# Semaphore counting offsets for the diagonal-block store hand-off in the feature phase and for the state-copy hand-off in the recurrence

A Trainium2 kernel in raw Bass, reviewed for correctness before it was run.

## The reference

~~~python
import numpy as np
import jax
import jax.numpy as jnp
def _softmax(x, axis=-1):
    return jax.nn.softmax(x, axis=axis)
def _gelu(x):
    return jax.nn.gelu(x, approximate=True)
def _silu(x):
    return jax.nn.silu(x)
def _sigmoid(x):
    return jax.nn.sigmoid(x)
def _layernorm(x, axis=-1, eps=1e-05):
    m = jnp.mean(x, axis=axis, keepdims=True)
    v = jnp.var(x, axis=axis, keepdims=True)
    return (x - m) / jnp.sqrt(v + eps)
def _scatter_add(tgt, idx, src, axis=0):
    return tgt.at[idx].add(src)
def _segment_sum(src, seg, n):
    return jax.ops.segment_sum(src, seg, n)
kernel_name = 'mk_audio_tower_d1_tok_audfeat256_r4_c56765'
def setup_inputs(seed: int=0):
    np.random.seed(seed)
    _w = jnp.asarray
    def _rec_inputs():
        import jax
        import jax.numpy as jnp
        _rk = jax.random.key(seed)
        x = -0.000392918 + 0.999932 * jax.random.normal(jax.random.fold_in(_rk, 1), (64, 750, 16), jnp.float32)
        return x
    x = _rec_inputs()
    def _L0_tok_setup():
        import jax, jax.numpy as jnp
        import numpy as np
        PATCH = 16
        STRIDE = 8
        EPS = 1e-05
        key = jax.random.key(seed)
        k1, k2, k3 = jax.random.split(key, 3)
        B, S, F, D = (128, 2048, 16, 64)
        in_dim = F * PATCH
        x = jax.random.normal(k1, (B, S, F), dtype=jnp.float32)
        bound = 1.0 / np.sqrt(in_dim)
        W = jax.random.uniform(k2, (D, in_dim), minval=-bound, maxval=bound, dtype=jnp.float32)
        b = jax.random.uniform(k3, (D,), minval=-bound, maxval=bound, dtype=jnp.float32)
        gamma = jnp.ones((D,), dtype=jnp.float32)
        beta = jnp.zeros((D,), dtype=jnp.float32)
        return {'x': x, 'W': W, 'b': b, 'gamma': gamma, 'beta': beta}
    _L0_tok_all = _L0_tok_setup()
    _L0_tok_in = {k: v for k, v in _L0_tok_all.items() if k in ('W', 'b', 'gamma', 'beta')}
    del _L0_tok_all
    def _L0_attn_setup():
        import jax, jax.numpy as jnp
        import numpy as np
        S, B, D, H, DH = (128, 32, 64, 8, 32)
        LN_EPS = 1e-05
        def elu_p1(x):
            return jax.nn.elu(x) + 1.0
        def sum_norm(x):
            return x / jnp.sum(x, axis=-1, keepdims=True)
        def layer_norm(x, g, b):
            mu = jnp.mean(x, axis=-1, keepdims=True)
            var = jnp.mean(jnp.square(x - mu), axis=-1, keepdims=True)
            return (x - mu) * jax.lax.rsqrt(var + LN_EPS) * g + b
        def _fast_rnn_forward(x, slow_W, out_W, ln_g, ln_b):
            slen, bsz, _ = x.shape
            o = layer_norm(x, ln_g, ln_b)
            qkv = jnp.einsum('sbd,ed->sbe', o, slow_W)
            qkv = qkv.reshape(slen, bsz, H, 5 * DH + 2)
            q, k, v, rk, rv, beta, rbeta = jnp.split(qkv, [DH, 2 * DH, 3 * DH, 4 * DH, 5 * DH, 5 * DH + 1], axis=-1)
            beta = jax.nn.sigmoid(beta)
            rbeta = jax.nn.sigmoid(rbeta)
            q = sum_norm(elu_p1(q))
            k = sum_norm(elu_p1(k))
            rk = jax.nn.softmax(rk, axis=-1)
            def ff_step(W, inp):
                qt, kt, vt, bt = inp
                v_old = jnp.einsum('bhij,bhj->bhi', W, kt)
                W = W + (bt * (vt - v_old))[..., :, None] * kt[..., None, :]
                z = jnp.einsum('bhij,bhj->bhi', W, qt)
                return (W, z)
            W0 = jnp.zeros((bsz, H, DH, DH), x.dtype)
            _, z = jax.lax.scan(ff_step, W0, (q, k, v, beta))
            def rec_step(carry, inp):
                R, h = carry
                zt, kt, vt, bt = inp
                q_rec = jax.nn.softmax(h, axis=-1)
                v_old = jnp.einsum('bhij,bhj->bhi', R, kt)
                R = R + (bt * (vt - v_old))[..., :, None] * kt[..., None, :]
                h = zt + jnp.einsum('bhij,bhj->bhi', R, q_rec)
                return ((R, h), h)
            R0 = jnp.zeros((bsz, H, DH, DH), x.dtype)
            h0 = jnp.zeros((bsz, H, DH), x.dtype)
            _, hs = jax.lax.scan(rec_step, (R0, h0), (z, rk, rv, rbeta))
            out = hs.reshape(slen, bsz, H * DH)
            out = jnp.einsum('sbe,de->sbd', out, out_W)
            return x + out
        key = jax.random.key(seed)
        k1, k2, k3 = jax.random.split(key, 3)
        x = jax.random.normal(k1, (S, B, D), jnp.float32)
        slow_W = jax.random.normal(k2, (H * (5 * DH + 2), D), jnp.float32) * 0.02
        out_W = jax.random.normal(k3, (D, H * DH), jnp.float32) * 0.02
        ln_g = jnp.ones((D,), jnp.float32)
        ln_b = jnp.zeros((D,), jnp.float32)
        return {'x': x, 'slow_W': slow_W, 'out_W': out_W, 'ln_g': ln_g, 'ln_b': ln_b}
    _L0_attn_all = _L0_attn_setup()
    _L0_attn_in = {k: v for k, v in _L0_attn_all.items() if k in ('slow_W', 'out_W', 'ln_g', 'ln_b')}
    del _L0_attn_all
    def _L0_ffn_setup():
        import jax, jax.numpy as jnp
        import numpy as np
        B, S, D, F, E, K = (8, 512, 64, 256, 8, 2)
        key = jax.random.key(seed)
        ks = jax.random.split(key, 10)
        s = 0.02
        return {'x': jax.random.normal(ks[0], (B, S, D), dtype=jnp.float32), 'Wr': jax.random.normal(ks[1], (D, E), dtype=jnp.float32) * s, 'W1s': jax.random.normal(ks[2], (D, F), dtype=jnp.float32) * s, 'b1s': jnp.zeros((F,), dtype=jnp.float32), 'W2s': jax.random.normal(ks[3], (F, D), dtype=jnp.float32) * s, 'b2s': jnp.zeros((D,), dtype=jnp.float32), 'W1p': jax.random.normal(ks[4], (E, D, F), dtype=jnp.float32) * s, 'b1p': jnp.zeros((E, F), dtype=jnp.float32), 'W2p': jax.random.normal(ks[5], (E, F, D), dtype=jnp.float32) * s, 'b2p': jnp.zeros((E, D), dtype=jnp.float32)}
    _L0_ffn_all = _L0_ffn_setup()
    _L0_ffn_in = {k: v for k, v in _L0_ffn_all.items() if k in ('Wr', 'W1s', 'b1s', 'W2s', 'b2s', 'W1p', 'b1p', 'W2p', 'b2p')}
    del _L0_ffn_all
    return {'x': x, 'L0_tok_W': _L0_tok_in['W'], 'L0_tok_b': _L0_tok_in['b'], 'L0_tok_gamma': _L0_tok_in['gamma'], 'L0_tok_beta': _L0_tok_in['beta'], 'L0_attn_slow_W': _L0_attn_in['slow_W'], 'L0_attn_out_W': _L0_attn_in['out_W'], 'L0_attn_ln_g': _L0_attn_in['ln_g'], 'L0_attn_ln_b': _L0_attn_in['ln_b'], 'L0_ffn_Wr': _L0_ffn_in['Wr'], 'L0_ffn_W1s': _L0_ffn_in['W1s'], 'L0_ffn_b1s': _L0_ffn_in['b1s'], 'L0_ffn_W2s': _L0_ffn_in['W2s'], 'L0_ffn_b2s': _L0_ffn_in['b2s'], 'L0_ffn_W1p': _L0_ffn_in['W1p'], 'L0_ffn_b1p': _L0_ffn_in['b1p'], 'L0_ffn_W2p': _L0_ffn_in['W2p'], 'L0_ffn_b2p': _L0_ffn_in['b2p']}
def reference(x, L0_tok_W, L0_tok_b, L0_tok_gamma, L0_tok_beta, L0_attn_slow_W, L0_attn_out_W, L0_attn_ln_g, L0_attn_ln_b, L0_ffn_Wr, L0_ffn_W1s, L0_ffn_b1s, L0_ffn_W2s, L0_ffn_b2s, L0_ffn_W1p, L0_ffn_b1p, L0_ffn_W2p, L0_ffn_b2p):
    import jax
    import jax.numpy as jnp
    def _L0_tok_ref(x, W, b, gamma, beta):
        import jax, jax.numpy as jnp
        import numpy as np
        PATCH = 16
        STRIDE = 8
        EPS = 1e-05
        B, S, F = x.shape
        starts = jnp.arange(0, S - PATCH + 1, STRIDE)
        idx = starts[:, None] + jnp.arange(PATCH)[None, :]
        patches = x[:, idx, :].reshape(B, idx.shape[0], PATCH * F)
        y = jnp.einsum('bpi,di->bpd', patches, W) + b
        mu = jnp.mean(y, axis=-1, keepdims=True)
        var = jnp.mean(jnp.square(y - mu), axis=-1, keepdims=True)
        return (y - mu) * jax.lax.rsqrt(var + EPS) * gamma + beta
    def _L0_attn_ref(x, slow_W, out_W, ln_g, ln_b):
        import jax, jax.numpy as jnp
        import numpy as np
        S, B, D, H, DH = (128, 32, 64, 8, 32)
        LN_EPS = 1e-05
        def elu_p1(x):
            return jax.nn.elu(x) + 1.0
        def sum_norm(x):
            return x / jnp.sum(x, axis=-1, keepdims=True)
        def layer_norm(x, g, b):
            mu = jnp.mean(x, axis=-1, keepdims=True)
            var = jnp.mean(jnp.square(x - mu), axis=-1, keepdims=True)
            return (x - mu) * jax.lax.rsqrt(var + LN_EPS) * g + b
        def _fast_rnn_forward(x, slow_W, out_W, ln_g, ln_b):
            slen, bsz, _ = x.shape
            o = layer_norm(x, ln_g, ln_b)
            qkv = jnp.einsum('sbd,ed->sbe', o, slow_W)
            qkv = qkv.reshape(slen, bsz, H, 5 * DH + 2)
            q, k, v, rk, rv, beta, rbeta = jnp.split(qkv, [DH, 2 * DH, 3 * DH, 4 * DH, 5 * DH, 5 * DH + 1], axis=-1)
            beta = jax.nn.sigmoid(beta)
            rbeta = jax.nn.sigmoid(rbeta)
            q = sum_norm(elu_p1(q))
            k = sum_norm(elu_p1(k))
            rk = jax.nn.softmax(rk, axis=-1)
            def ff_step(W, inp):
                qt, kt, vt, bt = inp
                v_old = jnp.einsum('bhij,bhj->bhi', W, kt)
                W = W + (bt * (vt - v_old))[..., :, None] * kt[..., None, :]
                z = jnp.einsum('bhij,bhj->bhi', W, qt)
                return (W, z)
            W0 = jnp.zeros((bsz, H, DH, DH), x.dtype)
            _, z = jax.lax.scan(ff_step, W0, (q, k, v, beta))
            def rec_step(carry, inp):
                R, h = carry
                zt, kt, vt, bt = inp
                q_rec = jax.nn.softmax(h, axis=-1)
                v_old = jnp.einsum('bhij,bhj->bhi', R, kt)
                R = R + (bt * (vt - v_old))[..., :, None] * kt[..., None, :]
                h = zt + jnp.einsum('bhij,bhj->bhi', R, q_rec)
                return ((R, h), h)
            R0 = jnp.zeros((bsz, H, DH, DH), x.dtype)
            h0 = jnp.zeros((bsz, H, DH), x.dtype)
            _, hs = jax.lax.scan(rec_step, (R0, h0), (z, rk, rv, rbeta))
            out = hs.reshape(slen, bsz, H * DH)
            out = jnp.einsum('sbe,de->sbd', out, out_W)
            return x + out
        return _fast_rnn_forward(x, slow_W, out_W, ln_g, ln_b)
    def _L0_ffn_ref(x, Wr, W1s, b1s, W2s, b2s, W1p, b1p, W2p, b2p):
        import jax, jax.numpy as jnp
        import numpy as np
        B, S, D, F, E, K = (8, 512, 64, 256, 8, 2)
        gelu = lambda t: jax.nn.gelu(t, approximate=False)
        shared = gelu(x @ W1s + b1s) @ W2s + b2s
        rw = jax.nn.softmax(x @ Wr, axis=-1)
        topw, topi = jax.lax.top_k(rw, K)
        topw = topw / jnp.sum(topw, axis=-1, keepdims=True)
        mask = jnp.sum(jax.nn.one_hot(topi, E, dtype=topw.dtype) * topw[..., None], axis=-2)
        h = gelu(jnp.einsum('bsd,edf->bsef', x, W1p) + b1p)
        priv = jnp.einsum('bsef,efd->bsed', h, W2p) + b2p
        routed = jnp.einsum('bsed,bse->bsd', priv, mask)
        return shared + routed
    h = _L0_tok_ref(x, L0_tok_W, L0_tok_b, L0_tok_gamma, L0_tok_beta)
    h = h + _L0_attn_ref(_layernorm(h, axis=-1), L0_attn_slow_W, L0_attn_out_W, L0_attn_ln_g, L0_attn_ln_b)
    h = h + _L0_ffn_ref(_layernorm(h, axis=-1), L0_ffn_Wr, L0_ffn_W1s, L0_ffn_b1s, L0_ffn_W2s, L0_ffn_b2s, L0_ffn_W1p, L0_ffn_b1p, L0_ffn_W2p, L0_ffn_b2p)
    return h
_drawn_inputs = setup_inputs
def setup_inputs(seed=0):
    import zlib
    import numpy as np
    out = dict(_drawn_inputs(seed))
    spreads = {'L0_tok_gamma': (1.0, 0.2),
     'L0_tok_beta': (0.0, 0.1),
     'L0_attn_ln_g': (1.0, 0.6),
     'L0_attn_ln_b': (0.0, 0.8),
     'L0_ffn_b1s': (0.0, 0.8),
     'L0_ffn_b2s': (0.0, 0.1),
     'L0_ffn_b1p': (0.0, 0.8),
     'L0_ffn_b2p': (0.0, 0.311)}
    factors = {'L0_attn_slow_W': 8.0,
     'L0_attn_out_W': 8.0,
     'L0_ffn_W1s': 4.33,
     'L0_ffn_W2s': 3.672,
     'L0_ffn_W1p': 6.176,
     'L0_ffn_W2p': 5.229}
    for name, (base, spread) in spreads.items():
        noise = np.random.default_rng([zlib.crc32(name.encode()), seed]).standard_normal(out[name].shape)
        drawn = base * np.exp(spread * noise) if base else spread * noise
        out[name] = jnp.asarray(drawn.astype(out[name].dtype))
    for name, factor in factors.items():
        out[name] = (out[name] * factor).astype(out[name].dtype)
    return out
~~~

## The kernel before

This version passed the check below.

Parts that the change does not touch are left out, as marked.

~~~python
from contextlib import ExitStack
import numpy as np
import concourse.bass as bass
from concourse import mybir
F32 = mybir.dt.float32
ALU = mybir.AluOpType
ACT = mybir.ActivationFunctionType
AX = mybir.AxisListType
S = 64
B = 92
DM = 64
H = 8
D = 32
HQ = H // 4
NT = B // 2
HD = H * D
NCH = B + 1
BLK = 16
NB = S // BLK
NP = 3 * HD + 2 * HD + 2 * H
EPS = 1e-5
E = 8
FC = 18
# ... lines 24 to 43 left out
def embed(nc, io, sb, res, oT):
    P2 = [(0, 24), (24, NT)]
    with ExitStack() as ctx:
        def tile(name, shape):
            return ctx.enter_context(nc.sbuf_tensor(name, shape, F32))
        def sem(name):
            return ctx.enter_context(nc.semaphore(name))
# ... lines 51 to 61 left out
        yP = ctx.enter_context(nc.psum_tensor("yP", [128, 6 * 512], F32))
        tP = ctx.enter_context(nc.psum_tensor("tP", [64, 2, 512], F32))
# ... lines 64 to 75 left out
        with nc.Block() as block:
# ... lines 77 to 104 left out
            def _(act):
# ... lines 106 to 109 left out
                for g in range((NT + 3) // 4):
                    w = min(4, NT - 4 * g) * 128
                    act.wait_ge(s_tr, g + 1)
                    nc.scalar.copy(oT[:, g * 512:g * 512 + w], tP[:, g % 2, 0:w]).then_inc(s_ev, 1)
            @block.gpsimd
            def _(pool):
                nc.gpsimd.memset(mhalf[:], -0.5).then_inc(s_half, 1)
                pool.wait_ge(s_half, 1)
                for ln in range(3):
                    for p, (a, b) in enumerate(P2):
                        pool.wait_ge(s_var, 2 * ln + p + 1)
                        nc.gpsimd.tensor_tensor(rstd[:, a:b], var[:, a:b], mhalf[:, a:b], ALU.pow).then_inc(s_rstd, 1)
            @block.vector
            def _(dve):
# ... lines 124 to 167 left out
def features(nc, io, sb, oT):
    OWN = 3
    with ExitStack() as ctx:
        def tile(name, shape):
            return ctx.enter_context(nc.sbuf_tensor(name, shape, F32))
        def sem(name):
            return ctx.enter_context(nc.semaphore(name))
        ident = sb["ident"]
        w = tile("slow_w", [DM, NP])
        ot = tile("o_tile", [DM, 2, 128])
        low = tile("min_qk", [128, 2 * HD])
        top = tile("max_rk", [128, H])
        feat = tile("feat", [128, 3 * HD])
        tot = tile("feat_sum", [128, 3 * H])
        rtot = tile("feat_rsum", [128, 3 * H])
        gate = tile("gate", [128, 2 * H])
        fn = tile("feat_n", [128, 2, 3 * HD])
        ft = tile("feat_t", [128, 2, 3 * HD])
        val = tile("val", [128, 2, 2 * HD + 2 * H])
        diag = tile("diag", [128, 2, 2, HD])
        pq = ctx.enter_context(nc.psum_tensor("proj", [128, 3, 512], F32))
        pt = ctx.enter_context(nc.psum_tensor("turned", [128, 512], F32))
        pg = ctx.enter_context(nc.psum_tensor("gram", [128, 4, 512], F32))
        s_w = sem("f_w")
        s_ot = sem("f_ot")
        s_proj = sem("f_proj")
        s_low = sem("f_low")
        s_exp = sem("f_exp")
        s_rk0 = sem("f_rk0")
        s_rk1 = sem("f_rk1")
        s_pqdve = sem("f_pqdve")
        s_pqact = sem("f_pqact")
        s_gate = sem("f_gate")
        s_gexp = sem("f_gexp")
        s_rs = sem("f_rs")
        s_fn = sem("f_fn")
        s_val = sem("f_val")
        s_tr = sem("f_tr")
        s_ft = sem("f_ft")
        s_alone = sem("f_alone")
        s_gr = sem("f_gr")
        s_dg = sem("f_dg")
        s_out = [[sem(f"f_out{p}{j}") for j in range(3)] for p in range(2)]
        s_dve = sem("f_dve")
        with nc.Block() as block:
            @block.sync
            def _(sp):
                sp.dma_start(w[:], io["slow_w"]).then_inc(s_w, 16)
                def body(n, p):
                    sp.wait_ge(s_ft, 2 * n + 2)
                    sp.dma_start(io["feat"][n], ft[:, p, :]).then_inc(s_out[p][0], 16)
                    for g in range(HQ):
                        src = ft[:, p, (4 + g) * 128:(5 + g) * 128].rearrange("p (b a s) -> p a b s", b=2, a=2)
                        dst = io["rk"][:, g].rearrange("p a (n b s) -> p n a b s", b=2, s=S // 2)
                        for half in range(2):
                            sp.dma_start(dst[:, n, half], src[:, half]).then_inc(s_out[p][0], 16)
                    sp.wait_ge(s_val, n + 1)
                    sp.dma_start(io["val"][n], val[:, p, :]).then_inc(s_out[p][1], 16)
                    sp.wait_ge(s_dg, n + 1)
                    for y in range(2):
                        sp.dma_start(io["diag"][y][n], diag[:, p, y, :]).then_inc(s_out[p][2], 16)
                over_tiles(sp, body)
                for p in range(2):
                    sp.wait_ge(s_out[p][0], 80 * (NT // 2))
                    sp.wait_ge(s_out[p][1], 16 * (NT // 2))
                    sp.wait_ge(s_out[p][2], 32 * (NT // 2))
            def stored(eng, n, p, which, per=16):
                if isinstance(n, int):
                    if n < 2:
                        return
                    eng.wait_ge(s_out[p][which], per * (n // 2))
                else:
                    eng.wait_ge(s_out[p][which], (n - p) * (per // 2))
            def after(eng, sem_, v):
                if not isinstance(v, int) or v > 0:
                    eng.wait_ge(sem_, v)
            @block.gpsimd
            def _(pool):
                def body(n, p):
                    after(pool, s_proj, n - 1)
                    nc.gpsimd.tensor_copy(ot[:, p, :], oT[:, bass.ts(n, 128)]).then_inc(s_ot, 1)
                    pool.wait_ge(s_rs, n + 1)
                    after(pool, s_tr, 2 * n - 2)
                    f3 = feat[:].rearrange("p (g d) -> p g d", d=D)
                    nc.gpsimd.tensor_tensor(fn[:, p, :].rearrange("p (g d) -> p g d", d=D), f3,
                                            bc(rtot[:], 2, D), ALU.mult).then_inc(s_fn, 1)
                over_tiles(pool, body)
            @block.tensor
            def _(pe):
                def project(n, p):
                    pe.wait_ge(s_ot, n + 1)
                    after(pe, s_pqdve, n)
                    after(pe, s_pqact, n)
                    nc.tensor.matmul(pq[:, 0, :], ot[:, p, :], w[:, 0:512], start=True, stop=True)
                    nc.tensor.matmul(pq[:, 1, 0:HD + 2 * H], ot[:, p, :], w[:, 2 * HD:3 * HD + 2 * H], start=True,
                                     stop=True)
                    nc.tensor.matmul(pq[:, 2, :], ot[:, p, :], w[:, 3 * HD + 2 * H:NP], start=True,
                                     stop=True).then_inc(s_proj, 1)
                def grams(n, p):
                    pe.wait_ge(s_fn, n + 1)
                    after(pe, s_ft, 2 * n)
                    after(pe, s_dg, n)
                    for j in range(4):
                        last = nc.tensor.transpose(pt[:, j * 128:(j + 1) * 128],
                                                   fn[:, p, j * 128:(j + 1) * 128], ident[:])
                    last.then_inc(s_tr, 1)
                    for j in range(2):
                        last = nc.tensor.transpose(pg[:, j, 256:384], fn[:, p, (4 + j) * 128:(5 + j) * 128], ident[:])
                    last.then_inc(s_tr, 1)
                    pe.wait_ge(s_ft, 2 * n + 2)
                    nc.tensor.sem_inc(s_alone, 1)
                    for y in range(2):
                        for g in range(HQ):
                            c = (2 + 2 * y + g) * 128
                            for tb in range(4):
                                for h4 in range(4):
                                    q = slice(32 * h4, 32 * h4 + 32)
                                    cc = c + 32 * tb
                                    o = (y * HQ + g) * 32
                                    last = nc.tensor.matmul(pg[32 * tb:32 * tb + 32, h4, o:o + 32],
                                                            ft[q, p, cc:cc + 32], ft[q, p, cc:cc + 32],
                                                            start=True, stop=True)
                    last.then_inc(s_gr, 1)
                pe.wait_ge(s_w, 16)
                project(0, 0)
                def body(n, p):
                    if isinstance(n, int) and n == NT - 1:
                        grams(n, p)
                        return
                    project(n + 1, 1 - p)
                    grams(n, p)
                over_tiles(pe, body)
            @block.scalar
            def _(act):
                def body(n, p):
                    act.wait_ge(s_proj, n + 1)
                    stored(act, n, p, 1)
                    nc.scalar.copy(val[:, p, 0:2 * HD], pq[:, 2, :]).then_inc(s_pqact, 1)
                    act.wait_ge(s_low, n + 1)
                    nc.scalar.activation(low[:], low[:], ACT.Exp).then_inc(s_exp, 1)
                    act.wait_ge(s_gate, n + 1)
                    nc.scalar.activation(gate[:], gate[:], ACT.Exp, scale=-1.0).then_inc(s_gexp, 1)
                    act.wait_ge(s_rk0, n + 1)
                    nc.scalar.activation(feat[:, 2 * HD:3 * HD], feat[:, 2 * HD:3 * HD], ACT.Exp).then_inc(s_rk1, 1)
                    act.wait_ge(s_tr, 2 * n + 1)
                    stored(act, n, p, 0, 80)
                    nc.scalar.copy(ft[:, p, 0:512], pt[:]).then_inc(s_ft, 1)
                    act.wait_ge(s_tr, 2 * n + 2)
                    nc.scalar.copy(ft[:, p, 512:768].rearrange("p (a b) -> p a b", a=2),
                                   pg[:, 0:2, 256:384]).then_inc(s_ft, 1)
                over_tiles(act, body)
            @block.vector
            def _(dve):
                def scale_diag(n, p):
                    dve.wait_ge(s_gr, n + 1)
                    stored(dve, n, p, 2, 32)
                    for y in range(2):
                        for g in range(HQ):
                            o = (y * HQ + g) * 32
                            b4 = val[:, p, 2 * HD + y * H + 4 * g:2 * HD + y * H + 4 * g + 4]
                            last = nc.vector.tensor_tensor(
                                diag[:, p, y, g * 128:(g + 1) * 128].rearrange("p (h s) -> p h s", s=32),
                                pg[:, :, o:o + 32], bc(b4, 2, 32), ALU.mult)
                    last.then_inc(s_dg, 1)
                def body(n, p):
                    f3 = feat[:].rearrange("p (g d) -> p g d", d=D)
                    dve.wait_ge(s_proj, n + 1)
                    after(dve, s_exp, n)
                    nc.vector.tensor_scalar(low[:], pq[:, 0, :], 0.0, None, ALU.min).then_inc(s_low, 1)
                    r3 = pq[:, 1, 0:HD].rearrange("p (g d) -> p g d", d=D)
                    nc.vector.tensor_reduce(top[:], r3, AX.X, ALU.max).then_inc(s_dve, 1)
                    nc.vector.tensor_copy(gate[:], pq[:, 1, HD:HD + 2 * H]).then_inc(s_gate, 1)
                    after(dve, s_fn, n)
                    dve.wait_ge(s_dve, OWN * n + 1)
                    nc.vector.tensor_tensor(f3[:, 2 * H:3 * H, :], r3, bc(top[:], 2, D),
                                            ALU.subtract).then_inc(s_rk0, 1)
                    dve.wait_ge(s_exp, n + 1)
                    nc.vector.scalar_tensor_tensor(out=feat[:, 0:2 * HD], in0=pq[:, 0, :], scalar=0.0, in1=low[:],
                                                   op0=ALU.max, op1=ALU.add).then_inc(s_pqdve, 1)
                    dve.wait_ge(s_gexp, n + 1)
                    nc.vector.tensor_scalar(gate[:], gate[:], 1.0, None, ALU.add).then_inc(s_dve, 1)
                    dve.wait_ge(s_rk1, n + 1)
                    dve.wait_ge(s_pqdve, n + 1)
                    nc.vector.tensor_reduce(tot[:], f3, AX.X, ALU.add).then_inc(s_dve, 1)
                    dve.wait_ge(s_dve, OWN * n + 2)
                    dve.wait_ge(s_pqact, n + 1)
                    stored(dve, n, p, 1)
                    nc.vector.reciprocal(val[:, p, 2 * HD:2 * HD + 2 * H], gate[:]).then_inc(s_val, 1)
                    dve.wait_ge(s_dve, OWN * n + 3)
                    nc.vector.reciprocal(rtot[:], tot[:]).then_inc(s_rs, 1)
                    if not (isinstance(n, int) and n == 0):
                        scale_diag(n - 1, 1 - p)
                over_tiles(dve, body)
                scale_diag(NT - 1, (NT - 1) % 2)
def inverses(nc, io):
    with ExitStack() as ctx:
        def tile(name, shape):
            return ctx.enter_context(nc.sbuf_tensor(name, shape, F32))
        def sem(name):
            return ctx.enter_context(nc.semaphore(name))
        HS = S // 2
# ... lines 369 to 373 left out
        s_done = sem("i_done")
        s_out = sem("i_out")
        s_dve = sem("i_dve")
        parts = [(y, half) for y in range(2) for half in range(2)]
        with nc.Block() as block:
            @block.sync
            def _(sp):
                for k, (y, half) in enumerate(parts):
# ... lines 382 to 385 left out
                    if k >= 1:
# ... lines 387 to 389 left out
                        sp.dma_start(dst[:, hh * HS:(hh + 1) * HS, :],
                                     tt[:, yy, hh * HS:(hh + 1) * HS, :]).then_inc(s_out, 16)
                yy, hh = parts[-1]
                sp.wait_ge(s_done, len(parts))
                dst = io["tinv"][yy][:].rearrange("n (b t) c -> (n b) t c", b=2)
                sp.dma_start(dst[:, hh * HS:(hh + 1) * HS, :],
                             tt[:, yy, hh * HS:(hh + 1) * HS, :]).then_inc(s_out, 16)
                sp.wait_ge(s_out, 16 * len(parts))
            @block.gpsimd
            def _(pool):
                nc.gpsimd.memset(tt[:], 0.0).then_inc(s_init, 1)
                pool.wait_ge(s_init, 1)
                for x in range(BLK):
                    diag = tt[:].rearrange("p y (k x) (h t) -> p (y k) x h t", x=BLK, t=BLK)[:, :, x, :, x]
                    last = nc.gpsimd.memset(diag, 1.0)
                last.then_inc(s_init, 1)
            @block.vector
            def _(dve):
                own = Chain(s_dve)
                dve.wait_ge(s_init, 2)
                for k, (y, half) in enumerate(parts):
# ... lines 411 to 427 left out
                    dve.wait_ge(s_dve, own.n)
                    nc.vector.sem_inc(s_done, 1)
def solve(nc, io):
    with ExitStack() as ctx:
        def tile(name, shape):
            return ctx.enter_context(nc.sbuf_tensor(name, shape, F32))
        def sem(name):
            return ctx.enter_context(nc.semaphore(name))
        ROUNDS = NB - 1
# ... lines 437 to 446 left out
        pg = ctx.enter_context(nc.psum_tensor("s_gram", [128, 4, 512], F32))
        pu = ctx.enter_context(nc.psum_tensor("s_pu", [128, 2, 512], F32))
        pr = ctx.enter_context(nc.psum_tensor("s_pr", [128, 2, 512], F32))
# ... lines 450 to 463 left out
        def after(eng, sem_, v):
            if not isinstance(v, int) or v > 0:
                eng.wait_ge(sem_, v)
        def loaded(eng, n, p):
            if isinstance(n, int):
                eng.wait_ge(s_in[p], 64 * (n // 2 + 1))
            else:
                eng.wait_ge(s_in[p], (n - p) * 32 + 64)
        def stored(eng, sems, n, p):
            if isinstance(n, int):
                if n >= 2:
                    eng.wait_ge(sems[p], 16 * (n // 2))
            else:
                eng.wait_ge(sems[p], (n - p) * 8)
        with nc.Block() as block:
            @block.sync
            def _(sp):
# ... lines 481 to 498 left out
                def body(n, p):
                    if not (isinstance(n, int) and n < 2):
                        load(n, p)
                        store(n - 2, p)
# ... lines 503 to 505 left out
                for p in range(2):
                    sp.wait_ge(s_uout[p], 16 * (NT // 2))
                    sp.wait_ge(s_zout[p], 16 * (NT // 2))
            @block.gpsimd
            def _(pool):
                pool.wait_ge(s_c, 32)
                def body(n, p):
                    loaded(pool, n, p)
                    for y in range(2):
                        c3 = tc[:, p, y, :].rearrange("p (h t) -> p h t", t=BLK)
                        gates = val[:, p, 2 * HD + y * H:2 * HD + (y + 1) * H]
                        nc.gpsimd.tensor_tensor(c3, c3, bc(gates, 2, BLK), ALU.mult).then_inc(s_tb, 1)
                    for y in range(2):
                        after(pool, s_pu[y], (ROUNDS + 1) * (n - 1))
                        pool.wait_ge(s_tb, 2 * n + y + 1)
                        c3 = tc[:, p, y, :].rearrange("p (h t) -> p h t", t=BLK)
                        nc.gpsimd.tensor_tensor(tx[p][:, y].rearrange("p h (k t) -> p h k t", t=BLK),
                                                bc(c3, 2, 8), bc(bc(own_blk[:], 1, H), 3, BLK),
                                                ALU.mult).then_inc(s_tx, 1)
# ... lines 525 to 585 left out
            def _(act):
                def body(n, p):
                    for k in range(ROUNDS + 1):
                        for y in range(2):
                            act.wait_ge(s_pu[y], (ROUNDS + 1) * n + k + 1)
                            if k == 0:
                                if y == 1:
                                    stored(act, s_uout, n, p)
                                after(act, s_pz, n - 1)
                            nc.scalar.copy(u[:, p, y, :], pu[:, y, 0:HD]).then_inc(s_u[y], 1)
                    act.wait_ge(s_pz, n + 1)
                    stored(act, s_zout, n, p)
                    nc.scalar.copy(zo[:, p, :], pr[:, 0, 0:HQ * 128]).then_inc(s_z, 1)
                over_tiles(act, body)
# ... lines 600 to 606 left out
                                            bc(bc(m, 1, HQ), 1, 4), ALU.mult).then_inc(s_gm, 1)
                def residual(n, p, y, k):
                    dve.wait_ge(s_pr[y], ROUNDS * n + k + 1)
                    nc.vector.tensor_tensor(r[:, y, :], val[:, p, y * HD:(y + 1) * HD], pr[:, y, 0:HD],
                                            ALU.subtract).then_inc(s_r[y], 1)
                def body(n, p):
                    loaded(dve, n, p)
                    after(dve, s_pz, n - 1)
                    after(dve, s_pr[1], ROUNDS * (n - 1))
                    mask(n, p, 0)
                    mask(n, p, 1)
                    for k in range(ROUNDS):
                        for y in range(2):
                            residual(n, p, y, k)
                        if k == 0:
                            mask(n, p, 2)
                over_tiles(dve, body)
def recur(nc, io, hs):
    STREAMS = [(0, 48), (48, B - 48)]
    W = 96
    HALF = S // 2
    with ExitStack() as ctx:
        def tile(name, shape):
            return ctx.enter_context(nc.sbuf_tensor(name, shape, F32))
        def sem(name):
            return ctx.enter_context(nc.semaphore(name))
        def sems(name):
            return [sem(f"r_{name}{i}") for i in range(2)]
        rk = tile("r_rk", [128, HQ, 2, B * HALF])
        u = tile("r_u", [128, 2, B // 4, HD])
        see = tile("r_see", [128, HALF, 16])
        q = [tile(f"r_q{i}", [128, W, 4]) for i in range(2)]
        am = [tile(f"r_am{i}", [128, 2, W, 4]) for i in range(2)]
        hc = [tile(f"r_h{i}", [128, W]) for i in range(2)]
        ht = [tile(f"r_ht{i}", [128, 3, D]) for i in range(2)]
        et = [tile(f"r_et{i}", [128, 3, D]) for i in range(2)]
        st = [tile(f"r_st{i}", [128, 3, 4]) for i in range(2)]
        pa = [ctx.enter_context(nc.psum_tensor(f"r_pa{i}", [128, 2, 512], F32)) for i in range(2)]
        ph = [ctx.enter_context(nc.psum_tensor(f"r_ph{i}", [128, 512], F32)) for i in range(2)]
        s_rk, s_u, s_z, s_see, s_q0 = ([sem(f"r_in_{k}{half}") for half in range(2)] for k in
                                       ("rk", "u", "z", "see", "q0"))
        s_pad = sem("r_pad")
        s_q = sems("q")
        s_a = sems("a")
        s_am = sems("am")
        s_rq = sems("rq")
        s_h = sems("h")
        s_hs = sems("hs")
        s_ht = sems("ht")
        s_mx = sems("mx")
        s_sub = sems("sub")
        s_exp = sems("exp")
        s_sum = sems("sum")
        s_rec = sems("rec")
        s_nrm = sems("nrm")
        with nc.Block() as block:
            @block.sync
            def _(sp):
                for i in range(2):
                    sp.dma_start(q[i][:], io["first_q"]).then_inc(s_q0[i], 16)
                sp.dma_start(see[:], io["see4"]).then_inc(s_see[0], 16)
                for half in range(2):
                    sp.dma_start(rk[:, :, half, :], io["rk"][:, :, half, :]).then_inc(s_rk[half], 16)
                    for b in range(4):
                        n0, r0 = b // 2, (b % 2) * S + half * HALF
                        src = io["u2"][n0:NT:2, r0:r0 + HALF, :].rearrange("n s c -> s n c")
                        sp.dma_start(u[32 * b:32 * b + 32, half], src).then_inc(s_u[half], 16)
                    if half == 0:
                        sp.dma_start(hs[:].rearrange("p g b s -> p (g b s)"),
                                     io["z"][:].rearrange("p g n c -> p (g n c)")).then_inc(s_z[0], 16)
            @block.tensor
            def _(pe):
                def step(t, halves):
                    for i, (b0, nb) in enumerate(STREAMS):
                        pe.wait_ge(s_q[i], t + 1)
                        for half in range(halves):
                            for g in range(HQ):
                                for b in range(0, nb, 4):
                                    c = g * nb + b
                                    w = rk[:, g, half, (b0 + b) * HALF:(b0 + b + 4) * HALF]
                                    last = nc.tensor.matmul(pa[i][:, half, 4 * c:4 * c + 16], w, q[i][:, c:c + 4, :],
                                                            start=True, stop=True)
                            last.then_inc(s_a[i], 1)
                    for i, (b0, nb) in enumerate(STREAMS):
                        pe.wait_ge(s_am[i], t + 1 if halves == 1 else 2 * t + 2 - HALF)
                        for g in range(HQ):
                            for b in range(0, nb, 4):
                                c = g * nb + b
                                for half in range(halves):
                                    last = nc.tensor.matmul(ph[i][:, 4 * c:4 * c + 16],
                                                            u[:, half, (b0 + b) // 4, g * 128:(g + 1) * 128],
                                                            am[i][:, half, c:c + 4, :], start=(half == 0),
                                                            stop=(half == halves - 1))
                        last.then_inc(s_rq[i], 1)
                pe.wait_ge(s_rk[0], 16)
                pe.wait_ge(s_u[0], 64)
                with pe.Fori(0, HALF) as t:
                    step(t, 1)
                pe.wait_ge(s_rk[1], 16)
                pe.wait_ge(s_u[1], 64)
                with pe.Fori(HALF, S) as t:
                    step(t, 2)
            @block.scalar
            def _(act):
                with act.Fori(0, S) as t:
                    for i in range(2):
                        act.wait_ge(s_sub[i], t + 1)
                        nc.scalar.activation(et[i][:], et[i][:], ACT.Exp).then_inc(s_exp[i], 1)
            @block.gpsimd
            def _(pool):
                for i, (b0, nb) in enumerate(STREAMS):
                    last = nc.gpsimd.memset(hc[i][:], 0.0)
                last.then_inc(s_pad, 1)
                with pool.Fori(0, S) as t:
                    for i, (b0, nb) in enumerate(STREAMS):
                        pool.wait_ge(s_h[i], t + 1)
                        nc.gpsimd.tensor_copy(hs[:, :, b0:b0 + nb, t],
                                              hc[i][:, 0:HQ * nb].rearrange("p (g b) -> p g b", g=HQ)).then_inc(
                                                  s_hs[i], 1)
            @block.vector
            def _(dve):
                def mask(t, i, half, halves):
                    b0, nb = STREAMS[i]
                    dve.wait_ge(s_a[i], t + 1 if halves == 1 else 2 * t + 1 + half - HALF)
                    k = HQ * nb // 4
                    now = see[:, t, :] if halves == 1 else see[:, t - HALF, :] if half else see[:, HALF - 1, :]
                    nc.vector.tensor_tensor(
                        am[i][:, half, 0:HQ * nb, :].rearrange("p (k w) h -> p k (w h)", w=4),
                        pa[i][:, half, 0:4 * HQ * nb].rearrange("p (k w) -> p k w", k=k),
                        bc(now, 1, k), ALU.mult).then_inc(s_am[i], 1)
                def softmax(t, i):
                    b0, nb = STREAMS[i]
                    dve.wait_ge(s_rq[i], t + 1)
                    dve.wait_ge(s_hs[i], t)
                    for h4 in range(4):
                        r = slice(32 * h4, 32 * h4 + 32)
                        last = nc.vector.tensor_tensor(
                            hc[i][r, 0:HQ * nb].rearrange("p (g b) -> p g b", g=HQ),
                            ph[i][r, 0:4 * HQ * nb].rearrange("p (g b h) -> p g b h", g=HQ, h=4)[:, :, :, h4],
                            hs[r, :, b0:b0 + nb, t], ALU.add)
                    last.then_inc(s_h[i], 1)
                    dve.wait_ge(s_h[i], t + 1)
                    nc.vector.transpose(ht[i][:].rearrange("p k d -> p (k d)"), hc[i][:]).then_inc(s_ht[i], 1)
                    dve.wait_ge(s_ht[i], t + 1)
                    nc.vector.tensor_reduce(st[i][:, :, 0], ht[i][:], AX.X, ALU.max).then_inc(s_mx[i], 1)
                    dve.wait_ge(s_mx[i], t + 1)
                    nc.vector.tensor_tensor(et[i][:], ht[i][:], bc(st[i][:, :, 0], 2, D),
                                            ALU.subtract).then_inc(s_sub[i], 1)
                def spread(t, i):
                    dve.wait_ge(s_exp[i], t + 1)
                    nc.vector.tensor_reduce(st[i][:, :, 1], et[i][:], AX.X, ALU.add).then_inc(s_sum[i], 1)
                    dve.wait_ge(s_sum[i], t + 1)
                    nc.vector.reciprocal(st[i][:, :, 2], st[i][:, :, 1]).then_inc(s_rec[i], 1)
                    dve.wait_ge(s_rec[i], t + 1)
                    nc.vector.tensor_tensor(et[i][:], et[i][:], bc(st[i][:, :, 2], 2, D),
                                            ALU.mult).then_inc(s_nrm[i], 1)
                    dve.wait_ge(s_nrm[i], t + 1)
                    for h4 in range(4):
                        r = slice(32 * h4, 32 * h4 + 32)
                        last = nc.vector.transpose(q[i][r, :, h4], et[i][r].rearrange("p k d -> p (k d)"))
                    last.then_inc(s_q[i], 1)
                def step(t, halves):
                    for i in range(2):
                        for half in range(halves):
                            mask(t, i, half, halves)
                    for i in range(2):
                        softmax(t, i)
                        spread(t, i)
                for i in range(2):
                    dve.wait_ge(s_q0[i], 16)
                    nc.vector.sem_inc(s_q[i], 1)
                dve.wait_ge(s_pad, 1)
                dve.wait_ge(s_z[0], 16)
                dve.wait_ge(s_see[0], 16)
                with dve.Fori(0, HALF) as t:
                    step(t, 1)
                with dve.Fori(HALF, S) as t:
                    step(t, 2)
def ffn(nc, io, sb, res, hs):
    with ExitStack() as ctx:
        def tile(name, shape):
            return ctx.enter_context(nc.sbuf_tensor(name, shape, F32))
        def sem(name):
            return ctx.enter_context(nc.semaphore(name))
        ident, rows = sb["ident"], sb["rows"]
        n1 = tile("n1", [128, NT, DM])
        sq = tile("n1_sq", [128, NT, DM])
        nT = tile("n1_T", [DM, NT * 128])
        outw = tile("out_w", [128, HQ, DM])
        wr = tile("wr", [DM, E])
        w1 = tile("w1", [DM, FC, 128])
        b1 = tile("b1", [128, FC])
        w2 = tile("w2", [128, FC, DM])
        b2p = tile("b2p", [128, E, DM])
        earlier = tile("earlier", [128, E, E])
        stat = tile("f_stat", [128, 4, NT])
        mhalf = tile("f_mhalf", [128, NT])
        rw = tile("f_rw", [128, NT, E])
        wts = tile("f_wts", [128, NT, E])
        s_c = sem("p_const")
        s_o = sem("p_out")
        s_cen, s_sq, s_var, s_half, s_rstd, s_n1 = (sem(f"p_{k}") for k in ("cen", "sq", "var", "half", "rstd", "n1"))
        s_tr, s_ev = sem("p_tr"), sem("p_ev")
        s_log, s_sub, s_exp = sem("p_log"), sem("p_sub"), sem("p_exp")
        s_dve = sem("p_dve")
        with ExitStack() as inner:
            def psum(name, shape):
                return inner.enter_context(nc.psum_tensor(name, shape, F32))
            oP = psum("p_oP", [128, 6 * 512])
            tP = psum("p_tP", [64, 2, 512])
            gt = inner.enter_context(nc.sbuf_tensor("f_gt", [128, NT, E, E], F32))
            ge = inner.enter_context(nc.sbuf_tensor("f_ge", [128, NT, E, E], F32))
            PARTS = [(0, 24), (24, NT)]
            with nc.Block() as block:
# ... lines 821 to 850 left out
                def _(act):
# ... lines 852 to 859 left out
                    nc.scalar.activation(rw[:], rw[:], ACT.Exp).then_inc(s_exp, 1)
                @block.gpsimd
                def _(pool):
                    nc.gpsimd.memset(mhalf[:], -0.5).then_inc(s_half, 1)
                    pool.wait_ge(s_half, 1)
                    for p, (a, b) in enumerate(PARTS):
                        pool.wait_ge(s_var, p + 1)
                        nc.gpsimd.tensor_tensor(stat[:, 3, a:b], stat[:, 2, a:b], mhalf[:, a:b],
                                                ALU.pow).then_inc(s_rstd, 1)
                @block.vector
# ... lines 870 to 912 left out
        NG = NT // 2
# ... lines 914 to 918 left out
        pH = ctx.enter_context(nc.psum_tensor("g_hid", [128, 2, 512], F32))
        pE = [ctx.enter_context(nc.psum_tensor(f"g_exp{i}", [128, 2, 512], F32)) for i in range(2)]
        pS = [ctx.enter_context(nc.psum_tensor(f"g_sh{i}", [128, 512], F32)) for i in range(2)]
# ... lines 922 to 938 left out
        def after(eng, sem_, v):
            if not isinstance(v, int) or v > 0:
                eng.wait_ge(sem_, v)
        with nc.Block() as block:
            @block.tensor
            def _(pe):
# ... lines 945 to 968 left out
                over_groups(pe, body)
            @block.gpsimd
            def _(pool):
                def body(j, p):
                    after(pool, s_exp2, j - 1)
                    nc.gpsimd.tensor_copy(ng[:, p, :], nT[:, bass.ts(j, 256)]).then_inc(s_ng, 1)
                over_groups(pool, body)
            @block.scalar
# ... lines 977 to 984 left out
            def _(dve):
                def body(j, p):
# ... lines 987 to 1002 left out
                    dve.wait_ge(s_s, 2 * j + 2)
                    if isinstance(j, int):
                        after(dve, s_st[p], 32 * (j // 2))
                    else:
# ... lines 1007 to 1019 left out
def recur_and_ffn(nc, io, sb, res):
    with nc.sbuf_tensor("hs", [128, HQ, B, S], F32) as hs:
        recur(nc, io, hs)
        ffn(nc, io, sb, res, hs)
def program(nc, io):
    with ExitStack() as ctx:
        def tile(name, shape):
            return ctx.enter_context(nc.sbuf_tensor(name, shape, F32))
        def scratch(name, shape):
            return nc.dram_tensor(name, shape, F32, kind="Internal").ap()
# ... lines 1030 to 1038 left out
        with nc.sbuf_tensor("oT", [DM, NT * 128], F32) as oT:
# ... lines 1040 to 1044 left out
OUT = ((S, B, DM), "float32")
def kernel(**inputs):
# ... lines 1047 to 1084 left out
    for name, v in given.items():
        v = np.ascontiguousarray(v)
        arrays[f"in_{name}"] = v
        io[name] = nc.dram_tensor(f"in_{name}", v.shape, mybir.dt.from_np(v.dtype), kind="ExternalInput").ap()
    io["out"] = nc.dram_tensor("out", OUT[0], F32, kind="ExternalOutput").ap()
# ... lines 1090 to 1093 left out
~~~

## The change

The change removes waits whose threshold is zero on the first trip of a dynamic loop, by giving two semaphores an initial credit. In `features`, the sync engine adds 16 to each `s_out[p][2]` before the tile loop, and every wait on it is raised by 16. In `recur`, the pad memset of `hc[i]` now signals `s_hs[i]` itself, so the vector engine waits for `t + 1` there and the separate semaphore `s_pad` goes away. Data movement and arithmetic stay as they were.

~~~diff
--- before.py
+++ after.py
@@ -212,8 +212,10 @@
         with nc.Block() as block:
             @block.sync
             def _(sp):
                 sp.dma_start(w[:], io["slow_w"]).then_inc(s_w, 16)
+                for p in range(2):
+                    sp.sem_inc(s_out[p][2], 16)
                 def body(n, p):
                     sp.wait_ge(s_ft, 2 * n + 2)
                     sp.dma_start(io["feat"][n], ft[:, p, :]).then_inc(s_out[p][0], 16)
                     for g in range(HQ):
@@ -229,9 +231,9 @@
                 over_tiles(sp, body)
                 for p in range(2):
                     sp.wait_ge(s_out[p][0], 80 * (NT // 2))
                     sp.wait_ge(s_out[p][1], 16 * (NT // 2))
-                    sp.wait_ge(s_out[p][2], 32 * (NT // 2))
+                    sp.wait_ge(s_out[p][2], 32 * (NT // 2) + 16)
             def stored(eng, n, p, which, per=16):
                 if isinstance(n, int):
                     if n < 2:
                         return
@@ -319,9 +321,12 @@
             @block.vector
             def _(dve):
                 def scale_diag(n, p):
                     dve.wait_ge(s_gr, n + 1)
-                    stored(dve, n, p, 2, 32)
+                    if not isinstance(n, int):
+                        dve.wait_ge(s_out[p][2], (n - p) * 16 + 16)
+                    elif n >= 2:
+                        dve.wait_ge(s_out[p][2], 32 * (n // 2) + 16)
                     for y in range(2):
                         for g in range(HQ):
                             o = (y * HQ + g) * 32
                             b4 = val[:, p, 2 * HD + y * H + 4 * g:2 * HD + y * H + 4 * g + 4]
@@ -644,9 +649,8 @@
         pa = [ctx.enter_context(nc.psum_tensor(f"r_pa{i}", [128, 2, 512], F32)) for i in range(2)]
         ph = [ctx.enter_context(nc.psum_tensor(f"r_ph{i}", [128, 512], F32)) for i in range(2)]
         s_rk, s_u, s_z, s_see, s_q0 = ([sem(f"r_in_{k}{half}") for half in range(2)] for k in
                                        ("rk", "u", "z", "see", "q0"))
-        s_pad = sem("r_pad")
         s_q = sems("q")
         s_a = sems("a")
         s_am = sems("am")
         s_rq = sems("rq")
@@ -714,10 +718,9 @@
                         nc.scalar.activation(et[i][:], et[i][:], ACT.Exp).then_inc(s_exp[i], 1)
             @block.gpsimd
             def _(pool):
                 for i, (b0, nb) in enumerate(STREAMS):
-                    last = nc.gpsimd.memset(hc[i][:], 0.0)
-                last.then_inc(s_pad, 1)
+                    nc.gpsimd.memset(hc[i][:], 0.0).then_inc(s_hs[i], 1)
                 with pool.Fori(0, S) as t:
                     for i, (b0, nb) in enumerate(STREAMS):
                         pool.wait_ge(s_h[i], t + 1)
                         nc.gpsimd.tensor_copy(hs[:, :, b0:b0 + nb, t],
@@ -736,9 +739,9 @@
                         bc(now, 1, k), ALU.mult).then_inc(s_am[i], 1)
                 def softmax(t, i):
                     b0, nb = STREAMS[i]
                     dve.wait_ge(s_rq[i], t + 1)
-                    dve.wait_ge(s_hs[i], t)
+                    dve.wait_ge(s_hs[i], t + 1)
                     for h4 in range(4):
                         r = slice(32 * h4, 32 * h4 + 32)
                         last = nc.vector.tensor_tensor(
                             hc[i][r, 0:HQ * nb].rearrange("p (g b) -> p g b", g=HQ),
@@ -774,9 +777,8 @@
                         spread(t, i)
                 for i in range(2):
                     dve.wait_ge(s_q0[i], 16)
                     nc.vector.sem_inc(s_q[i], 1)
-                dve.wait_ge(s_pad, 1)
                 dve.wait_ge(s_z[0], 16)
                 dve.wait_ge(s_see[0], 16)
                 with dve.Fori(0, HALF) as t:
                     step(t, 1)
~~~

## The check

The check is the build for the chip, then a run in the instruction-level simulator with its race detector on. The run must end, and the outputs must be finite and agree with the reference within bounds. The ways it can end:

A. it passes
B. a data race: two accesses to the same memory (SBUF, PSUM or DRAM) that nothing orders, a PSUM bank conflict among them
C. a semaphore race: a wait that different increments can meet, or an increment or clear that is not ordered with a wait and can change what the wait sees
D. deadlock or hang: instructions wait on each other for ever, whether the build finds the cycle, the simulator stops, or the run times out
E. NaN or inf turns up in an output or on the way
F. wrong values: finite, but they differ from the reference by more than the check allows
G. a read of memory that was never written or still holds another tile's data, or an access out of bounds
H. the build refuses the kernel: no space, an operand or instruction that the hardware rules do not allow, or a check of the builder such as low-precision accumulation
I. the chip stops the program with an error

## The review, before the run

**`s_out[p][2]` counts, in `features`.** The writers are `sp.sem_inc(s_out[p][2], 16)` once per parity and two `diag` stores per tile, 16 each. NT is 46, so each parity sees 23 tiles. The total is 16 + 32·23 = 752, and the closing sync wait is `32 * (NT // 2) + 16` = 752.

- `scale_diag(0, 0)`, with an integer n, takes no wait, and `diag[:, 0]` has not been used yet.
- `scale_diag(1, 1)`, if reached with a loop value, waits for (1 − 1)·16 + 16 = 16. The credit alone meets it. The tile-1 stores wait for `s_dg` at 2, which this same call produces, so no DMA increment can stand in for the credit.
- `scale_diag(2, 0)` waits for 48, which is the credit plus both tile-0 stores. Tile-2 stores cannot start before `s_dg` reaches 3, so 48 is also the most the semaphore can hold then.
- The peeled tail `scale_diag(45, 1)` waits for 32·22 + 16 = 720. Tiles 1, 3, …, 43 give 22·32 + 16 = 720. Tile 44 gives the same sum on parity 0.

Every threshold equals the whole sum available at that moment, so a partial set of DMA completions cannot satisfy it. The loop and integer forms agree because n − p is 2·(n // 2). No other reader of index 2 is left, since the remaining `stored` calls use indices 0 and 1.

**Engine and DMA increments on one semaphore.** This is the place that deserves the least trust. The Trainium skill's page "DMA: Bandwidth & Descriptors" advises a dedicated semaphore that is zero at first DMA use, with waits at multiples of 16. Here it holds 16 at the first DMA. All waits remain multiples of 16, and the credit precedes the stores in sync program order. The same page describes the sequencer itself adding counts to a DMA's semaphore, so the sum should be sound. The remaining risk is a builder or detector rule against mixing the two sources.

**`s_hs[i]` counts, in `recur`.** The writers are one memset and 64 copies, all on gpsimd. At step t the vector engine waits for t + 1, which is the memset plus copies 0 … t − 1. At t = 0 only the memset can supply the 1, because copy 0 waits for `s_h[i]` at 1, and that follows this wait. At t = 63 the threshold is 64, the memset plus copies 0 … 62. Both `Fori` ranges use the absolute t, so the count continues across the split.

**`hc[i]` ordering.** The memset writes all 96 columns. Stream 1 fills only 2·44 = 88, so `nc.vector.transpose` reads eight pad columns. Each stream's first write and its transpose follow `dve.wait_ge(s_hs[i], t + 1)`, which covers its own memset. The old `s_pad` was needed for nothing else: `mask` touches `am`, `pa` and `see`. Memset to copy within gpsimd is ordered through the vector engine: memset, `s_hs`, vector add, `s_h`, copy.

**Reuse across steps.** The vector add at step t overwrites `hc[i]` only after copy t − 1 has completed, as before. The last copy is not waited for inside the block. That was also so in the passing version, where the total was 64 and the highest wait was 63.

**Deadlock.** The memsets and the credits have no wait before them on their own engines. The other waits form the chain that already ran.

**Leftovers.** The definition, increment and wait of `s_pad` all go, and `recur` is shown in full, so no dangling name remains. `(n - p) * 16 + 16` has the shape of `(n - p) * 32 + 64`, already used in `solve`. `sem_inc` is already used on the vector and tensor engines.

**Not altered.** Shapes, PSUM banks, layouts, dtypes and arithmetic are the same, so values and finiteness should match the earlier version.

Chances: A 87%, B 2%, C 5%, D 1%, E 0.5%, F 1%, G 0.5%, H 2.5%, I 0.5%.

Forecast: A.

## The result

The version passed the check.

## Which parts matter

Each of these was run through the same check:

- the change without its part at lines 233 to 233 (from `sp.wait_ge(s_out[p][2], 32 * (NT // 2))`) of the kernel before: failed with a semaphore race ("SemaphoreRace: SP (I-553) waits for semaphore $134 f_out02 >= 736, which can be met by SP (I-536) (incremented it to 736) and also by SP (I-537) (incremented it to 752): on hardware the wait may pass after either.")

## Why

**The closing wait on `s_out[p][2]`.** This is the one part that was run separately. NT is 46, so each parity stores 23 tiles, with two `diag` stores of 16 each per tile. With the credit from `sp.sem_inc(s_out[p][2], 16)` the full sum is 16 + 23·32 = 752, which is what `32 * (NT // 2) + 16` asks for.

With the old line kept, the wait stays at 736. Before tile 44, the last of parity 0, the semaphore holds 16 + 22·32 = 720. That tile's two stores raise it to 736 and then 752. The tool reported exactly those values on `f_out02`: the wait for 736 "can be met by SP (I-536)" and "also by SP (I-537)". The credit had stood in for one store, so the wait could pass with a `diag` store still in flight. At 752 the wait needs every increment, so only one state satisfies it.

**The waits in `scale_diag`.** The loop form `(n - p) * 16 + 16` and the integer form `32 * (n // 2) + 16` agree, because n − p is 2·(n // 2).

- At tile 2 the threshold is 48, the credit plus both tile-0 stores. The stores of tile 2 wait for `sp.wait_ge(s_dg, n + 1)`, which this same call raises, so 48 is also the most the semaphore can hold.
- At tile 45 the threshold is 720, and tiles 1 to 43 of that parity give 16 + 22·32 = 720.

Had the +16 been left off here, tile 2 would have waited for 32. The credit and one of the two stores meet that, so this wait alone would no longer cover the other store's read of `diag[:, 0]` (not run). Had the credit been left out and the raised waits kept, a loop-form wait for 16 at tile 1 would have had no supplier: the tile-1 stores wait for `s_dg` at 2, which comes after that wait (not run). Whether tile 1 takes the loop form depends on `over_tiles`, which is among the lines left out.

**`s_hs[i]` in `recur`.** The memset of `hc[i]` supplies 1 and each copy into `hs` adds 1. At trip t the vector engine passes `dve.wait_ge(s_hs[i], t + 1)`, so it has seen the memset and copies 0 to t − 1. Copy t cannot run early, because `pool.wait_ge(s_h[i], t + 1)` waits for the add that follows this wait. Every value therefore has one supplier. Both `Fori` ranges use the absolute t, so the count runs on at the split.

With `t` kept in place of `t + 1`, the first trip would have waited for 0. Nothing would then have ordered the memset before the vector add, since the wait on `s_pad` is gone. From the second trip on, the wait would have been one copy short, so the add could overwrite `hc[i]` while gpsimd still read it (not run).

**`s_pad`.** Its one reader was the vector engine before the loop, and its job was to put the memsets, which fill the pad columns, before the vector engine's use of `hc[i]`. Stream 1 fills 2·44 = 88 of the 96 columns of `hc[1]`, and the transpose reads them all. The first wait on `s_hs[i]` now covers that memset for each stream.

**What is not settled.** The pass shows the full set of edits works together. Only the closing wait has a run without it, so the need for each of the other edits rests on the counts above.

## On a chip

The pass does not show how a chip behaves when `s_out[p][2]` already holds 16 from a `sem_inc` at its first DMA; the Trainium skill's "DMA: Bandwidth & Descriptors" says that a DMA's semaphore should be a dedicated one and must be 0 at first DMA use. Each wait asks for the complete sum available at that point, which is the condition the same page gives for landed data, but nothing shown measures this mix on a chip.

## The review in hindsight

The forecast was right. The deciding step was "Every threshold equals the whole sum available at that moment, so a partial set of DMA completions cannot satisfy it". The run with the old closing wait bears this out: a threshold of 736 against a sum of 752 was reported as a semaphore race.

The review had computed that sum as 16 + 32·23 = 752 and matched it to the changed line. It also named the place of least trust, the sequencer credit on a DMA semaphore, and gave 5% to a semaphore race, which is the class that appeared when the closing wait was left unchanged. The pass closes its remaining doubt for this build and simulator, that a rule might forbid the mix. No step needs correction.

## What to carry to other kernels

When a semaphore gets an initial credit, list every wait on it, the closing drain included, and raise each one by the credit. A wait left behind can be met while an increment is still missing; here the race detector reported the wait because two different stores could satisfy it. For DMA semaphores, check that each threshold equals the whole sum that can have been issued by then, and note that a credit before the first DMA goes against the stated rule that the semaphore must be 0 there, which this simulator pass does not settle for a chip.
